# A change to a kernel

A Trainium2 kernel in Tile for eight cores. Each change is traced through the code before it is run; then its result is given, and at the end why.

## The inputs

From the reference program:

~~~python
kernel_name = 'mk_vit_tower_d1_tok_img512_r4_b1c55b'
~~~

The reference program's inputs, by name, type and shape, before any split over the cores:

~~~text
x: bfloat16 [64, 3, 224, 224]
L0_tok_W: bfloat16 [128, 2352]
L0_tok_b: bfloat16 [128]
L0_tok_class_token: bfloat16 [1, 128]
L0_tok_pos_embed: bfloat16 [65, 128]
L0_attn_Wx: bfloat16 [512, 128]
L0_attn_bx: bfloat16 [512]
L0_attn_Wfx: bfloat16 [512, 128]
L0_attn_bfx: bfloat16 [512]
L0_attn_Wslice: bfloat16 [32, 64]
L0_attn_bslice: bfloat16 [32]
L0_attn_Wq: bfloat16 [64, 64]
L0_attn_Wk: bfloat16 [64, 64]
L0_attn_Wv: bfloat16 [64, 64]
L0_attn_Wout: bfloat16 [128, 512]
L0_attn_bout: bfloat16 [128]
L0_attn_temperature: bfloat16 [1, 8, 1, 1]
L0_ffn_Wq: bfloat16 [128, 128]
L0_ffn_bq: bfloat16 [128]
L0_ffn_Wk: bfloat16 [128, 128]
L0_ffn_bk: bfloat16 [128]
L0_ffn_Wv: bfloat16 [128, 128]
L0_ffn_bv: bfloat16 [128]
L0_ffn_Wo: bfloat16 [128, 128]
L0_ffn_bo: bfloat16 [128]
L0_ffn_g1: bfloat16 [128]
L0_ffn_beta1: bfloat16 [128]
L0_ffn_g2: bfloat16 [128]
L0_ffn_beta2: bfloat16 [128]
L0_ffn_Wg: bfloat16 [128, 8]
L0_ffn_bg: bfloat16 [8]
L0_ffn_W1: bfloat16 [8, 128, 512]
L0_ffn_b1: bfloat16 [8, 512]
L0_ffn_W2: bfloat16 [8, 512, 128]
L0_ffn_b2: bfloat16 [8, 128]
~~~

## The kernel

This version passes the check below. Lines that stand in the diff are not repeated here, as marked.

~~~python
import concourse.bass as bass
import concourse.tile as tile
from concourse import mybir
BF = mybir.dt.bfloat16
F32 = mybir.dt.float32
ALU = mybir.AluOpType
AF = mybir.ActivationFunctionType
AX = mybir.AxisListType.X
PSUM = bass.MemoryType.PSUM
EPS = 1e-5
def input_shard_spec():
    return {"x": (("core_a", "core_b", "hbm"), None, None, None)}
def kernel(tc, ins, outs):
# ... lines 14 to 45 stand in the diff
            eng.dma_start(out=t[:], in_=src)
            return t
        pos = load("pos", [N, 128], ins["L0_tok_pos_embed"][:, :], G)
        VR = ctile([19, 128], BF, "VR")
        vecs = ["L0_tok_b", "L0_tok_class_token", "L0_attn_bout", "L0_ffn_bq", "L0_ffn_bk", "L0_ffn_bv",
# ... lines 51 to 74 stand in the diff
        b1 = load("b1", [8, 512], ins["L0_ffn_b1"][:, :], G)
        b2 = load("b2", [8, 128], ins["L0_ffn_b2"][:, :], G)
        W1 = ctile([128, 8, 512], BF, "W1")
        W2 = ctile([128, 8, 4, 128], BF, "W2")
        for e in range(0, 8, 4):
# ... lines 80 to 92 stand in the diff
        V.memset(One[:], 1.0)
        row0 = ctile([128, N], BF, "row0")
        V.memset(row0[:], 0.0)
        V.memset(row0[0:1, :], 1.0)
        epsc = ctile([128, 1], F32, "epsc")
        V.memset(epsc[:], EPS)
        hm = ctile([128, 8, N], BF, "hm")
        G.memset(hm[:], 1.0)
        G.affine_select(out=hm[:], in_=hm[:], compare_op=ALU.is_ge, fill=0.0, base=0,
                        pattern=[[-16, 8], [0, N]], channel_multiplier=1)
        G.affine_select(out=hm[:], in_=hm[:], compare_op=ALU.is_ge, fill=0.0, base=15,
                        pattern=[[16, 8], [0, N]], channel_multiplier=-1)
        Irep = ctile([N, N, 8], BF, "Irep")
# ... lines 106 to 112 stand in the diff
        Wv_ = W[:].rearrange("p (r s) -> p r s", s=56)
        for k0 in range(0, 56, 8):
            tp = bank([128, 8, 128], BF, "tpW")
            for k in range(8):
                src = Wv_[:, :, k0 + k]
                T.transpose(tp[0:64, k], src, I[:])
                T.transpose(tp[64:128, k], src, I[:])
            if (k0 // 8) % 2:
                V.tensor_copy(out=WT[:, k0:k0 + 8], in_=tp[:])
            else:
                S.copy(out=WT[:, k0:k0 + 8], in_=tp[:])
        tpp = bank([128, 128], BF, "tpp")
        T.transpose(tpp[:, 0:N], pos[:], I[0:N, 0:N])
        T.transpose(tpp[:, 66:85], VR[:], I[0:19, 0:19])
        posT = ctile([128, N], F32, "posT")
        V.tensor_copy(out=posT[:], in_=tpp[:, 0:N])
        col = ctile([128, 19], F32, "col")
        V.tensor_copy(out=col[:], in_=tpp[:, 66:85])
        colb = ctile([128, 19], BF, "colb")
        V.tensor_copy(out=colb[:], in_=tpp[:, 66:85])
        C_tokb, C_cls, C_bout, C_bq, C_bk, C_bv, C_bo, C_g1, C_be1, C_g2, C_be2 = [col[:, i:i + 1] for i in range(11)]
        hcls = ctile([128, 1], F32, "hcls")
        V.tensor_tensor(out=hcls[:], in0=C_cls, in1=posT[:, 0:1], op=ALU.mult)
        tps = bank([128, 32], BF, "tps")
        T.transpose(tps[:], WS2[:], I[0:32, 0:32])
        BDs = ctile([128, 64], BF, "BDs")
        V.memset(BDs[:], 0.0)
        V.tensor_copy(out=BDs[0:64, 0:32], in_=tps[0:64, :])
        V.tensor_copy(out=BDs[64:128, 32:64], in_=tps[64:128, :])
        rtemp = ctile([128, 8], F32, "rtemp")
        V.reciprocal(out=rtemp[:], in_=temp[:])
        GI = ctile([128, 384], BF, "GI")
        gps = bank([128, 256], F32, "gps")
        for a in range(4):
            T.matmul(gps[:, 64 * a:64 * a + 64], lhsT=Wx[:, a], rhs=BDs[:], start=True, stop=True)
        V.tensor_tensor(out=GI[:, 0:256].rearrange("p (h m) -> p h m", h=8),
                        in0=gps[:].rearrange("p (h m) -> p h m", h=8),
                        in1=rtemp[:][:, :, None].to_broadcast([128, 8, 32]), op=ALU.mult)
        V.tensor_copy(out=GI[:, 256:384], in_=I[:])
        g0p = bank([1, 256], F32, "g0p")
        for a in range(4):
            T.matmul(g0p[:, 64 * a:64 * a + 64], lhsT=colb[:, 11 + a:12 + a], rhs=BDs[:], start=True, stop=True)
        g0 = ctile([128, 256], BF, "g0")
        V.memset(g0[:], 0.0)
        g0f = ctile([1, 256], F32, "g0f")
        V.tensor_tensor(out=g0f[:].rearrange("p (h m) -> p h m", h=8), in0=g0p[:].rearrange("p (h m) -> p h m", h=8),
                        in1=bsl[:][:, None, :].to_broadcast([1, 8, 32]), op=ALU.add)
        V.tensor_tensor(out=g0[0:1, :].rearrange("p (h m) -> p h m", h=8),
                        in0=g0f[:].rearrange("p (h m) -> p h m", h=8),
                        in1=rtemp[0:1, :][:, :, None].to_broadcast([1, 8, 32]), op=ALU.mult)
        rs = ctile([128, 4], F32, "rs")
        V.tensor_reduce(out=rs[:], in_=Wfx[:], axis=AX, op=ALU.add)
        cc = ctile([128, 4], F32, "cc")
        V.tensor_tensor(out=cc[:], in0=col[:, 15:19], in1=rs[:], op=ALU.subtract)
        V.tensor_scalar(out=cc[:], in0=cc[:], scalar1=1.0 / 128, scalar2=None, op0=ALU.mult)
        F = ctile([128, 4, 128], BF, "F")
        V.tensor_tensor(out=F[:], in0=Wfx[:], in1=cc[:][:, :, None].to_broadcast([128, 4, 128]), op=ALU.add)
        btp = bank([128, 128], F32, "btp")
        T.matmul(btp[:], lhsT=BD["Wk"][:], rhs=BD["Wq"][:], start=True, stop=True)
        BT2 = ctile([128, 128], BF, "BT2")
        S.activation(out=BT2[:], in_=btp[:], func=AF.Copy, scale=0.125)
        bfp = bank([128, 512], F32, "bfp")
        T.matmul(bfp[:], lhsT=BT2[:], rhs=F[:].rearrange("p a d -> p (a d)"), start=True, stop=True)
        BFw = ctile([128, 4, 128], BF, "BFw")
        S.copy(out=BFw[:].rearrange("p a d -> p (a d)"), in_=bfp[:])
        wop = bank([128, 4, 128], BF, "wop")
        for a in range(4):
            T.transpose(wop[:, a], Wout[:, 128 * a:128 * a + 128], I[:])
        WoT = ctile([128, 4, 128], BF, "WoT")
        S.copy(out=WoT[:], in_=wop[:])
        vop = bank([128, 512], F32, "vop")
        T.matmul(vop[:], lhsT=BD["Wv"][:], rhs=WoT[:].rearrange("p a d -> p (a d)"), start=True, stop=True)
        VO = ctile([128, 4, 128], BF, "VO")
        S.copy(out=VO[:].rearrange("p a d -> p (a d)"), in_=vop[:])
        Mh = ctile([128, 2, 4, 128], BF, "Mh")
        Ch = ctile([128, 2, 4, 128], BF, "Ch")
        for r in range(2):
            mp = bank([128, 4, 128], F32, "mp")
            cp_ = bank([128, 4, 128], F32, "cp_")
            for a in range(4):
                T.matmul(mp[:, a], lhsT=F[64 * r:64 * r + 64, a], rhs=BFw[64 * r:64 * r + 64, a], start=True, stop=True)
            for a in range(4):
                T.matmul(cp_[:, a], lhsT=F[64 * r:64 * r + 64, a], rhs=VO[64 * r:64 * r + 64, a], start=True, stop=True)
            V.tensor_copy(out=Mh[:, r], in_=mp[:])
            S.copy(out=Ch[:, r], in_=cp_[:])
        bop = bank([128, 1], F32, "bop")
        T.matmul(bop[:], lhsT=FW["Wo"][:], rhs=colb[:, 5:6], start=True, stop=True)
        bo2 = ctile([128, 1], F32, "bo2")
# ... lines 201 to 468 stand in the diff
~~~

## The check

Each version is built for the chip and then run in the instruction-level simulator with its race detector on. The run must end, and the outputs must be finite and agree with the reference within bounds. A version can fail by a data race, a semaphore race, a deadlock, NaN or inf, wrong values, a read of memory that it has not written, or a refusal by the build. The simulator fills memory that was never written with NaN and refuses most reads of bytes that still belong to an earlier tile. Tile gives a tile its slot at its first write; tiles of one tag take their slots in the order in which the code first writes them, while other ready work may be reordered; a deadlock over slots is found when the kernel is built.

## Change 1, to the kernel above

~~~diff
--- before.py
+++ after.py
@@ -14,32 +14,37 @@
     nc = tc.nc
     V, S, G, T, SP = nc.vector, nc.scalar, nc.gpsimd, nc.tensor, nc.sync
     out = outs[0]
-    NG, GB = 2, 4
     N = 65
-    TG = GB * N
     x = ins["x"]
-    with tc.tile_pool(name="const", bufs=1) as cp, tc.tile_pool(name="work", bufs=2) as wp, \
-            tc.tile_pool(name="ps", bufs=4, space=PSUM) as ps1, \
-            tc.tile_pool(name="ps2", bufs=2, space=PSUM) as ps2:
+    with tc.tile_pool(name="const", bufs=1) as cp, tc.tile_pool(name="work", bufs=4) as wp, \
+            tc.tile_pool(name="moe", bufs=2) as qp_, tc.tile_pool(name="ps", bufs=8, space=PSUM) as ps1:
         def bank(shape, dt=F32, name="bank"):
             return ps1.tile(shape, dt, name=name, tag="b1")
-        def bank2(shape, dt=F32, name="bank2"):
-            return ps2.tile(shape, dt, name=name, tag="b2")
         def ctile(shape, dt, name):
             return cp.tile(shape, dt, name=name)
+        S.preload_act_table_set("natural_log_exp_and_others")
+        I = ctile([128, 128], BF, "I")
+        V.memset(I[:], 0.0)
+        G.affine_select(out=I[:], in_=I[:], compare_op=ALU.not_equal, fill=1.0, base=0, pattern=[[-1, 128]],
+                        channel_multiplier=1)
+        BD = {}
+        for nm in ("Wq", "Wk", "Wv"):
+            BD[nm] = ctile([128, 128], BF, "BD" + nm)
+            V.memset(BD[nm][:], 0.0)
         W = ctile([128, 64 * 56], BF, "Wtok")
         SP.dma_start(out=W[:, 0:1176], in_=ins["L0_tok_W"][:, 0:1176])
         S.dma_start(out=W[:, 1176:2352], in_=ins["L0_tok_W"][:, 1176:2352])
-        xt = ctile([128, GB, 8, 448], BF, "xt")
+        V.memset(W[:, 2352:], 0.0)
+        xt = ctile([128, 4, 8, 448], BF, "xt")
         q = 0
         engs = [SP, S, G]
-        for b in range(GB):
+        for b in range(4):
             for c in range(3):
-                for g in range(NG):
+                for g in range(2):
                     p0 = 64 * g + 14 * c
                     engs[q % 3].dma_start(
                         out=xt[p0:p0 + 14, b],
-                        in_=x[g * GB + b, c].rearrange("(h i k) w -> i h (k w)", i=14, k=2))
+                        in_=x[g * 4 + b, c].rearrange("(h i k) w -> i h (k w)", i=14, k=2))
                     q += 1
         def load(name, shape, src, eng):
             t = ctile(shape, BF, name)
@@ -51,24 +56,21 @@
                 "L0_ffn_bo", "L0_ffn_g1", "L0_ffn_beta1", "L0_ffn_g2", "L0_ffn_beta2"]
         for i, v in enumerate(vecs):
             src = ins[v][:, :] if v.endswith("token") else ins[v][:].rearrange("(a d) -> a d", a=1)
-            [G, SP][i % 2].dma_start(out=VR[i:i + 1, :], in_=src)
+            [G, SP, S][i % 3].dma_start(out=VR[i:i + 1, :], in_=src)
         SP.dma_start(out=VR[11:15, :], in_=ins["L0_attn_bx"][:].rearrange("(a d) -> a d", a=4))
-        SP.dma_start(out=VR[15:19, :], in_=ins["L0_attn_bfx"][:].rearrange("(a d) -> a d", a=4))
-        Wx = load("Wx", [128, 4, 128], ins["L0_attn_Wx"][:, :].rearrange("(a p) d -> p a d", p=128), SP)
-        Wfx = load("Wfx", [128, 4, 128], ins["L0_attn_Wfx"][:, :].rearrange("(a p) d -> p a d", p=128), SP)
-        Wout = load("Wout", [128, 512], ins["L0_attn_Wout"][:, :], SP)
+        S.dma_start(out=VR[15:19, :], in_=ins["L0_attn_bfx"][:].rearrange("(a d) -> a d", a=4))
         WS2 = ctile([32, 128], BF, "WS2")
         for i in range(2):
             G.dma_start(out=WS2[:, 64 * i:64 * i + 64], in_=ins["L0_attn_Wslice"][:, :])
-        bsl = load("bsl", [1, 32], ins["L0_attn_bslice"][:].rearrange("(a d) -> a d", a=1), G)
+        Wx = load("Wx", [128, 4, 128], ins["L0_attn_Wx"][:, :].rearrange("(a p) d -> p a d", p=128), SP)
         temp = load("temp", [128, 8],
                     ins["L0_attn_temperature"][:, :, :, :].rearrange("a h b c -> (a b c) h").to_broadcast([128, 8]), G)
-        BD = {}
-        for nm in ("Wq", "Wk", "Wv"):
-            BD[nm] = ctile([128, 128], BF, "BD" + nm)
-            G.memset(BD[nm][:], 0.0)
+        bsl = load("bsl", [1, 32], ins["L0_attn_bslice"][:].rearrange("(a d) -> a d", a=1), G)
+        Wfx = load("Wfx", [128, 4, 128], ins["L0_attn_Wfx"][:, :].rearrange("(a p) d -> p a d", p=128), S)
+        for nm, e in (("Wq", SP), ("Wk", S), ("Wv", G)):
             for i in range(2):
-                G.dma_start(out=BD[nm][64 * i:64 * i + 64, 64 * i:64 * i + 64], in_=ins["L0_attn_" + nm][:, :])
+                e.dma_start(out=BD[nm][64 * i:64 * i + 64, 64 * i:64 * i + 64], in_=ins["L0_attn_" + nm][:, :])
+        Wout = load("Wout", [128, 512], ins["L0_attn_Wout"][:, :], SP)
         FW = {nm: load("F" + nm, [128, 128], ins["L0_ffn_" + nm][:, :], SP) for nm in ("Wq", "Wk", "Wv", "Wo")}
         Wg = load("Wg", [128, 8], ins["L0_ffn_Wg"][:, :], G)
         bg = load("bg", [N, 8], ins["L0_ffn_bg"][:].rearrange("(a e) -> a e", a=1).to_broadcast([N, 8]), G)
@@ -80,13 +82,10 @@
             SP.dma_start(out=W1[:, e:e + 4], in_=ins["L0_ffn_W1"][e:e + 4].rearrange("e d f -> d e f"))
             SP.dma_start(out=W2[:, e:e + 4].rearrange("p e c o -> p e (c o)"),
                          in_=ins["L0_ffn_W2"][e:e + 4].rearrange("e (p c) o -> p e (c o)", c=4))
-        I = ctile([128, 128], BF, "I")
-        V.memset(I[:], 0.0)
-        G.affine_select(out=I[:], in_=I[:], compare_op=ALU.not_equal, fill=1.0, base=0, pattern=[[-1, 128]],
-                        channel_multiplier=1)
-        V.memset(W[:, 2352:], 0.0)
         Cm = ctile([128, 128], BF, "Cm")
         V.tensor_scalar(out=Cm[:], in0=I[:], scalar1=-1.0 / 128, scalar2=None, op0=ALU.add)
+        Cf = ctile([128, 128], F32, "Cf")
+        V.tensor_copy(out=Cf[:], in_=Cm[:])
         On = ctile([128, 128], BF, "On")
         V.memset(On[:], 1.0 / 128)
         One = ctile([128, 128], BF, "One")
@@ -106,7 +105,7 @@
         V.tensor_copy(out=Irep[:], in_=I[0:N, 0:N][:, :, None].to_broadcast([N, N, 8]))
         selE = ctile([8, 8, 128], BF, "selE")
         V.tensor_copy(out=selE[:], in_=I[0:8, 0:8][:, :, None].to_broadcast([8, 8, 128]))
-        rank = ctile([N, GB, 8], F32, "rank")
+        rank = ctile([N, 4, 8], F32, "rank")
         for e in range(8):
             V.memset(rank[:, :, e], float(8 - e))
         WT = ctile([128, 56, 128], BF, "WT")
@@ -201,268 +200,308 @@
         V.tensor_tensor(out=bo2[:], in0=bop[:], in1=C_bo, op=ALU.add)
         bq4 = ctile([128, 1], F32, "bq4")
         V.tensor_scalar(out=bq4[:], in0=C_bq, scalar1=0.25, scalar2=None, op0=ALU.mult)
-        xTs = [ctile([N, GB, 129], BF, "xT%d" % g) for g in range(NG)]
-        Vau = [ctile([N, GB, 8, 17], BF, "Vau%d" % g) for g in range(NG)]
-        BDa = [ctile([128, 2 * GB, 128], BF, "BDa%d" % g) for g in range(NG)]
-        for g in range(NG):
+        xTs = [ctile([N, 2, 129], BF, "xT%d" % g) for g in range(4)]
+        Vau = [ctile([N, 2, 8, 17], BF, "Vau%d" % g) for g in range(4)]
+        BDa = [ctile([128, 4, 128], BF, "BDa%d" % g) for g in range(4)]
+        for g in range(4):
             G.memset(xTs[g][:], 1.0)
             G.memset(Vau[g][:], 1.0)
             G.memset(BDa[g][:], 0.0)
-        pt = [bank([128, GB * 64], F32, "pt") for g in range(NG)]
-        for k in range(56):
-            for g in range(NG):
-                kk, j = divmod(k, 28)
-                rhs = xt[64 * g:64 * g + 42].rearrange("p b h (k w j) -> p (b h) k w j", k=2, j=28)[:, :, kk, :, j]
-                T.matmul(pt[g][:], lhsT=WT[64 * g:64 * g + 42, k], rhs=rhs, start=(k == 0), stop=(k == 55))
-        def layernorm(src, out_ap, eng=V):
-            xc = bank([128, TG], F32, "xc")
-            T.matmul(xc[:], lhsT=Cm[:], rhs=src, start=True, stop=True)
-            sq = wp.tile([128, TG], BF, name="sq")
+        def bc(ap, shape):
+            return ap.to_broadcast(shape)
+        def layernorm(src, width, out_ap, wide=False):
+            xc = bank([128, width], F32, "xc")
+            T.matmul(xc[:], lhsT=Cf[:] if wide else Cm[:], rhs=src, start=True, stop=True)
+            sq = wp.tile([128, width], BF, name="sq")
             S.activation(out=sq[:], in_=xc[:], func=AF.Square)
-            vr = bank([128, TG], F32, "vr")
+            yield
+            vr = bank([128, width], F32, "vr")
             T.matmul(vr[:], lhsT=On[:], rhs=sq[:], start=True, stop=True)
-            lv = wp.tile([128, TG], F32, name="lv")
+            lv = wp.tile([128, width], F32, name="lv")
             S.activation(out=lv[:], in_=vr[:], func=AF.Ln, bias=epsc[:])
-            rt = wp.tile([128, TG], F32, name="rt")
+            rt = wp.tile([128, width], F32, name="rt")
             S.activation(out=rt[:], in_=lv[:], func=AF.Exp, scale=-0.5)
+            yield
             V.tensor_tensor(out=out_ap, in0=xc[:], in1=rt[:], op=ALU.mult)
-        outT = ctile([104, 5, 128], BF, "outT")
-        fin = ctile([128, NG * TG], BF, "fin")
-        for g in range(NG):
-            hf = wp.tile([128, GB, N], F32, name="hf")
-            V.scalar_tensor_tensor(out=hf[:, :, 1:N], in0=pt[g][:].rearrange("p (b n) -> p b n", b=GB), scalar=C_tokb,
-                                   in1=posT[:, 1:N][:, None, :].to_broadcast([128, GB, 64]), op0=ALU.add, op1=ALU.mult)
-            V.tensor_copy(out=hf[:, :, 0:1], in_=hcls[:][:, None, :].to_broadcast([128, GB, 1]))
-            hb = wp.tile([128, TG], BF, name="hb")
-            V.tensor_copy(out=hb[:], in_=hf[:].rearrange("p b n -> p (b n)"))
-            xl = wp.tile([128, GB, N], BF, name="xl")
-            layernorm(hb[:], xl[:].rearrange("p b n -> p (b n)"))
+        flat = lambda t: t[:].rearrange("p b n -> p (b n)")
+        def attention(g, pt, tq, h1):
+            hf = wp.tile([128, 2, N], F32, name="hf")
+            V.scalar_tensor_tensor(out=hf[:, :, 1:N], in0=pt[:].rearrange("p (b n) -> p b n", b=2), scalar=C_tokb,
+                                   in1=bc(posT[:, 1:N][:, None, :], [128, 2, 64]), op0=ALU.add, op1=ALU.mult)
+            V.tensor_copy(out=hf[:, :, 0:1], in_=bc(hcls[:][:, None, :], [128, 2, 1]))
+            yield
+            xl = wp.tile([128, 2, N], BF, name="xl")
+            yield from layernorm(flat(hf), 2 * N, flat(xl), wide=True)
+            yield
             xT = xTs[g]
-            w = wp.tile([N, GB, 256], BF, name="w")
-            ZT = wp.tile([128, GB, 256], BF, name="ZT")
-            for b0 in range(0, GB, 2):
-                lg = bank2([N, 2, 512], F32, "lg")
-                for i in range(2):
-                    T.matmul(lg[:, i, 0:384], lhsT=xl[:, b0 + i], rhs=GI[:], start=True, stop=False)
-                    T.matmul(lg[:, i, 0:256], lhsT=row0[:], rhs=g0[:], start=False, stop=True)
-                lgv = lg[:, :, 0:256].rearrange("p i (h m) -> p i h m", h=8)
-                nm = wp.tile([N, 2, 8], F32, name="nm")
-                V.tensor_reduce(out=nm[:], in_=lgv, axis=AX, op=ALU.max)
-                e0 = wp.tile([N, 2, 8, 32], F32, name="e0")
-                V.tensor_tensor(out=e0[:], in0=lgv, in1=nm[:][:, :, :, None].to_broadcast([N, 2, 8, 32]),
-                                op=ALU.subtract)
-                S.activation(out=xT[:, b0:b0 + 2, 0:128], in_=lg[:, :, 256:384], func=AF.Copy, bias=1.0)
-                e1 = wp.tile([N, 2, 8, 32], BF, name="e1")
-                S.activation(out=e1[:], in_=e0[:], func=AF.Exp)
-                sm = wp.tile([N, 16], F32, name="sm")
-                V.tensor_reduce(out=sm[:], in_=e1[:].rearrange("p i h m -> p (i h) m"), axis=AX, op=ALU.add)
-                V.reciprocal(out=sm[:], in_=sm[:])
-                V.tensor_tensor(out=w[:, b0:b0 + 2].rearrange("p i (h m) -> p (i h) m", h=8),
-                                in0=e1[:].rearrange("p i h m -> p (i h) m"),
-                                in1=sm[:][:, :, None].to_broadcast([N, 16, 32]), op=ALU.mult)
-                zp = bank2([128, 2, 512], F32, "zp")
-                for i in range(2):
-                    for hf_ in range(2):
-                        T.matmul(zp[:, i, 129 * hf_:129 * hf_ + 129], lhsT=w[:, b0 + i, 128 * hf_:128 * hf_ + 128],
-                                 rhs=xT[:, b0 + i], start=True, stop=True)
-                zv = zp[:, :, 0:258].rearrange("p i (f d) -> p i f d", f=2)
-                rz = wp.tile([128, 2, 2], F32, name="rz")
-                V.tensor_scalar(out=rz[:], in0=zv[:, :, :, 128], scalar1=1e-5, scalar2=None, op0=ALU.add)
+            w = wp.tile([N, 2, 256], BF, name="w")
+            lgs = []
+            for i in range(2):
+                lg = bank([N, 384], F32, "lg")
+                lgs.append(lg)
+                T.matmul(lg[:], lhsT=xl[:, i], rhs=GI[:], start=True, stop=False)
+                T.matmul(lg[:, 0:256], lhsT=row0[:], rhs=g0[:], start=False, stop=True)
+                nm = wp.tile([N, 8], BF, name="nm%d" % i)
+                V.tensor_reduce(out=nm[:], in_=lg[:, 0:256].rearrange("p (h m) -> p h m", h=8), axis=AX, op=ALU.max,
+                                negate=True)
+                T.matmul(lg[:, 0:256].rearrange("p (h m) -> p h m", h=8), lhsT=I[0:N, 0:N],
+                         rhs=bc(nm[:][:, :, None], [N, 8, 32]), start=False, stop=True, skip_group_check=True)
+            yield
+            for i in range(2):
+                lg = lgs[i]
+                e1 = wp.tile([N, 8, 32], BF, name="e1%d" % i)
+                S.activation(out=e1[:].rearrange("p h m -> p (h m)"), in_=lg[:, 0:256], func=AF.Exp)
+                S.activation(out=xT[:, i, 0:128], in_=lg[:, 256:384], func=AF.Copy, bias=1.0)
+                sm = wp.tile([N, 8], F32, name="sm%d" % i)
+                V.tensor_reduce(out=sm[:], in_=e1[:], axis=AX, op=ALU.add)
+                rs_ = wp.tile([N, 8], F32, name="rs%d" % i)
+                V.reciprocal(out=rs_[:], in_=sm[:])
+                G.tensor_tensor(out=w[:, i].rearrange("p (h m) -> p h m", h=8), in0=e1[:],
+                                in1=bc(rs_[:][:, :, None], [N, 8, 32]), op=ALU.mult)
+            yield
+            zn = wp.tile([128, 4, 128], BF, name="zn")
+            for i in range(2):
+                zp = bank([128, 2, 129], F32, "zp")
+                for f in range(2):
+                    T.matmul(zp[:, f], lhsT=w[:, i, 128 * f:128 * f + 128], rhs=xT[:, i], start=True, stop=True)
+                rz = wp.tile([128, 2], F32, name="rz%d" % i)
+                V.tensor_scalar(out=rz[:], in0=zp[:, :, 128], scalar1=1e-5, scalar2=None, op0=ALU.add)
                 V.reciprocal(out=rz[:], in_=rz[:])
-                zn = wp.tile([128, 2, 2, 128], BF, name="zn")
-                V.tensor_tensor(out=zn[:], in0=zv[:, :, :, 0:128],
-                                in1=rz[:][:, :, :, None].to_broadcast([128, 2, 2, 128]), op=ALU.mult)
-                ztp = bank([128, 4, 128], BF, "ztp")
-                for i in range(2):
-                    for f in range(2):
-                        T.transpose(ztp[:, 2 * i + f], zn[:, i, f], I[:])
-                S.copy(out=ZT[:, b0:b0 + 2].rearrange("p i (f m) -> p (i f) m", f=2), in_=ztp[:])
-            wT = wp.tile([128, GB, 2, N], BF, name="wT")
-            wtp = bank([128, 2 * GB, 66], BF, "wtp")
-            for b in range(GB):
                 for f in range(2):
-                    T.transpose(wtp[:, 2 * b + f, 0:N], w[:, b, 128 * f:128 * f + 128], I[0:N, 0:N])
-            S.copy(out=wT[:].rearrange("p b f n -> p (b f) n"), in_=wtp[:, :, 0:N])
-            UT = wp.tile([128, 8, GB, 32], BF, name="UT")
-            for h0 in range(0, 8, 4):
-                up = bank([128, 4, GB, 32], F32, "up")
-                for h in range(h0, h0 + 4):
-                    T.matmul(up[:, h - h0], lhsT=Mh[:, h % 2, h // 2], rhs=ZT[:, :, 32 * h:32 * h + 32], start=True,
-                             stop=True)
-                S.copy(out=UT[:, h0:h0 + 4], in_=up[:])
-            sp_ = bank([128, 2 * GB, 32], F32, "sp")
-            for b in range(GB):
+                    S.activation(out=zn[:, 2 * i + f], in_=zp[:, f, 0:128], func=AF.Copy, scale=rz[:, f:f + 1])
+            yield
+            ztp = bank([128, 4, 128], BF, "ztp")
+            for k in range(4):
+                T.transpose(ztp[:, k], zn[:, k], I[:])
+            ZT = wp.tile([128, 2, 256], BF, name="ZT")
+            V.tensor_copy(out=ZT[:].rearrange("p i m -> p (i m)"), in_=ztp[:].rearrange("p i m -> p (i m)"))
+            wtp = bank([128, 4, 66], BF, "wtp")
+            for i in range(2):
+                for f in range(2):
+                    T.transpose(wtp[:, 2 * i + f, 0:N], w[:, i, 128 * f:128 * f + 128], I[0:N, 0:N])
+            wT = wp.tile([128, 4, N], BF, name="wT")
+            S.copy(out=wT[:], in_=wtp[:, :, 0:N])
+            yield
+            up = bank([128, 8, 2, 32], F32, "up")
+            for h in range(8):
+                T.matmul(up[:, h], lhsT=Mh[:, h % 2, h // 2], rhs=ZT[:, :, 32 * h:32 * h + 32], start=True, stop=True)
+            UT = wp.tile([128, 8, 2, 32], BF, name="UT")
+            S.copy(out=UT[:], in_=up[:])
+            vp = bank([128, 4, 128], F32, "vp")
+            for i in range(4):
+                b, f = divmod(i, 2)
+                for j in range(4):
+                    h = 4 * f + j
+                    T.matmul(vp[32 * j:32 * j + 32, i], lhsT=ZT[:, b, 32 * h:32 * h + 32], rhs=Ch[:, h % 2, h // 2],
+                             start=True, stop=True)
+            VP = wp.tile([128, 4, 128], BF, name="VP")
+            V.tensor_copy(out=VP[:], in_=vp[:])
+            yield
+            sp_ = bank([128, 4, 32], F32, "sp")
+            for b in range(2):
                 for h in range(8):
                     j = h % 4
                     T.matmul(sp_[32 * j:32 * j + 32, 2 * b + h // 4], lhsT=UT[:, h, b],
                              rhs=ZT[:, b, 32 * h:32 * h + 32], start=True, stop=True)
-            VP = wp.tile([128, 2 * GB, 128], BF, name="VP")
-            for i0 in range(0, 2 * GB, 4):
-                vp = bank([128, 4, 128], F32, "vp")
-                for i in range(i0, i0 + 4):
-                    b, f = divmod(i, 2)
-                    for j in range(4):
-                        h = 4 * f + j
-                        T.matmul(vp[32 * j:32 * j + 32, i - i0], lhsT=ZT[:, b, 32 * h:32 * h + 32],
-                                 rhs=Ch[:, h % 2, h // 2], start=True, stop=True)
-                V.tensor_copy(out=VP[:, i0:i0 + 4], in_=vp[:])
-            nm2 = wp.tile([128, 2 * GB], F32, name="nm2")
-            V.tensor_reduce(out=nm2[:], in_=sp_[:], axis=AX, op=ALU.max)
-            e2 = wp.tile([128, 2 * GB, 32], F32, name="e2")
-            V.tensor_tensor(out=e2[:], in0=sp_[:], in1=nm2[:][:, :, None].to_broadcast([128, 2 * GB, 32]),
-                            op=ALU.subtract)
-            e3 = wp.tile([128, 2 * GB, 32], BF, name="e3")
-            S.activation(out=e3[:], in_=e2[:], func=AF.Exp)
-            et = wp.tile([128, 2 * GB, 32], BF, name="et")
+            nm2 = wp.tile([128, 4], BF, name="nm2")
+            V.tensor_reduce(out=nm2[:], in_=sp_[:], axis=AX, op=ALU.max, negate=True)
+            T.matmul(sp_[:], lhsT=I[:], rhs=bc(nm2[:][:, :, None], [128, 4, 32]), start=False, stop=True,
+                     skip_group_check=True)
+            yield
+            e3 = wp.tile([128, 4, 32], BF, name="e3")
+            S.activation(out=e3[:], in_=sp_[:], func=AF.Exp)
+            et = wp.tile([128, 4, 32], BF, name="et")
             V.transpose(out=et[:], in_=e3[:])
-            s2 = wp.tile([128, 2 * GB], F32, name="s2")
-            V.tensor_reduce(out=s2[:], in_=e3[:], axis=AX, op=ALU.add)
-            V.reciprocal(out=s2[:], in_=s2[:])
             bda = BDa[g]
             for j in range(4):
                 V.tensor_copy(out=bda[32 * j:32 * j + 32, :, 32 * j:32 * j + 32], in_=et[32 * j:32 * j + 32])
-            Pm = wp.tile([128, 2 * GB, 128], BF, name="Pm")
-            for i0 in range(0, 2 * GB, 4):
-                pp = bank([128, 4, 128], F32, "pp")
-                for i in range(i0, i0 + 4):
-                    T.matmul(pp[:, i - i0], lhsT=bda[:, i], rhs=VP[:, i], start=True, stop=True)
-                V.tensor_tensor(out=Pm[:, i0:i0 + 4], in0=pp[:],
-                                in1=s2[:, i0:i0 + 4][:, :, None].to_broadcast([128, 4, 128]), op=ALU.mult)
-            op_ = bank([128, GB, N], F32, "op")
-            for b in range(GB):
+            s2 = wp.tile([128, 4], F32, name="s2")
+            V.tensor_reduce(out=s2[:], in_=e3[:], axis=AX, op=ALU.add)
+            V.reciprocal(out=s2[:], in_=s2[:])
+            yield
+            pp = bank([128, 4, 128], F32, "pp")
+            for i in range(4):
+                T.matmul(pp[:, i], lhsT=bda[:, i], rhs=VP[:, i], start=True, stop=True)
+            Pm = wp.tile([128, 4, 128], BF, name="Pm")
+            V.tensor_tensor(out=Pm[:], in0=pp[:], in1=bc(s2[:][:, :, None], [128, 4, 128]), op=ALU.mult)
+            yield
+            op_ = bank([128, 2, N], F32, "op")
+            for b in range(2):
                 for f in range(2):
-                    T.matmul(op_[:, b], lhsT=Pm[:, 2 * b + f], rhs=wT[:, b, f], start=(f == 0), stop=(f == 1))
-            h1 = wp.tile([128, TG], F32, name="h1")
-            V.scalar_tensor_tensor(out=h1[:], in0=op_[:].rearrange("p b n -> p (b n)"), scalar=C_bout,
-                                   in1=hf[:].rearrange("p b n -> p (b n)"), op0=ALU.add, op1=ALU.add)
-            h1b = wp.tile([128, TG], BF, name="h1b")
-            V.tensor_copy(out=h1b[:], in_=h1[:])
-            x2 = wp.tile([128, GB, N], BF, name="x2")
-            x2f = x2[:].rearrange("p b n -> p (b n)")
-            layernorm(h1b[:], x2f)
-            qp = bank([128, TG], F32, "qp")
-            T.matmul(qp[:], lhsT=FW["Wq"][:], rhs=x2f, start=True, stop=True)
-            qT = wp.tile([128, GB, N], BF, name="qT")
-            S.activation(out=qT[:].rearrange("p b n -> p (b n)"), in_=qp[:], func=AF.Identity, bias=bq4[:], scale=0.25)
-            kp = bank([128, TG], F32, "kp")
-            T.matmul(kp[:], lhsT=FW["Wk"][:], rhs=x2f, start=True, stop=True)
-            kT = wp.tile([128, GB, N], BF, name="kT")
-            S.activation(out=kT[:].rearrange("p b n -> p (b n)"), in_=kp[:], func=AF.Identity, bias=C_bk)
-            vp2 = bank([N, GB, 128], F32, "vp2")
-            for b in range(GB):
+                    T.matmul(op_[:, b], lhsT=Pm[:, 2 * b + f], rhs=wT[:, 2 * b + f], start=(f == 0), stop=(f == 1))
+            V.scalar_tensor_tensor(out=h1[:], in0=flat(op_), scalar=C_bout, in1=flat(hf), op0=ALU.add, op1=ALU.add)
+            yield
+            x2 = wp.tile([128, 2, N], BF, name="x2")
+            x2f = flat(x2)
+            yield from layernorm(h1[:], 2 * N, x2f, wide=True)
+            yield
+            qk = bank([128, 2, 2 * N], F32, "qk")
+            T.matmul(qk[:, 0], lhsT=FW["Wq"][:], rhs=x2f, start=True, stop=True)
+            T.matmul(qk[:, 1], lhsT=FW["Wk"][:], rhs=x2f, start=True, stop=True)
+            qT = wp.tile([128, 2, N], BF, name="qT")
+            S.activation(out=flat(qT), in_=qk[:, 0], func=AF.Identity, bias=bq4[:], scale=0.25)
+            kT = wp.tile([128, 2, N], BF, name="kT")
+            S.activation(out=flat(kT), in_=qk[:, 1], func=AF.Identity, bias=C_bk)
+            vp2 = bank([N, 2, 128], F32, "vp2")
+            for b in range(2):
                 T.matmul(vp2[:, b], lhsT=x2[:, b], rhs=FW["Wv"][:], start=True, stop=True)
             va = Vau[g]
-            for b in range(GB):
-                S.copy(out=va[:, b, :, 0:16], in_=vp2[:, b].rearrange("p (h d) -> p h d", h=8))
-            qb = wp.tile([128, GB, 8, N], BF, name="qb", tag="big1")
-            for b in range(GB):
-                V.tensor_tensor(out=qb[:, b], in0=qT[:, b][:, None, :].to_broadcast([128, 8, N]), in1=hm[:],
-                                op=ALU.mult)
-            PT = wp.tile([N, GB, 8, N], BF, name="PT", tag="big2")
-            for b in range(GB):
-                sc = bank2([N, 2, 512], F32, "sc")
+            S.copy(out=va[:].rearrange("p b h d -> p (b h) d")[:, :, 0:16],
+                   in_=vp2[:].rearrange("p b (h d) -> p (b h) d", h=8))
+            qb = wp.tile([128, 2, 8, N], BF, name="qb")
+            V.tensor_tensor(out=qb[:], in0=bc(qT[:][:, :, None, :], [128, 2, 8, N]),
+                            in1=bc(hm[:][:, None], [128, 2, 8, N]), op=ALU.mult)
+            yield
+            PT = wp.tile([N, 2, 8, N], BF, name="PT")
+            av = bank([N, 2, 136], F32, "av")
+            for b in range(2):
+                nm3 = wp.tile([N, 2, 4], BF, name="nm3%d" % b)
+                for f in range(2):
+                    sc = bank([N, 4, N], F32, "sc")
+                    for h in range(4):
+                        T.matmul(sc[:, h], lhsT=qb[:, b, 4 * f + h], rhs=kT[:, b], start=True, stop=True)
+                    V.tensor_reduce(out=nm3[:, f], in_=sc[:], axis=AX, op=ALU.max, negate=True)
+                dg = wp.tile([N, N, 8], BF, name="dg%d" % b)
+                V.tensor_tensor(out=dg[:], in0=Irep[:],
+                                in1=bc(nm3[:].rearrange("p f h -> p (f h)")[:, None, :], [N, N, 8]), op=ALU.mult)
+                yield
+                for f in range(2):
+                    st = bank([N, 4, N], F32, "st")
+                    T.matmul(st[:].rearrange("p h n -> p (h n)"), lhsT=kT[:, b],
+                             rhs=qb[:, b, 4 * f:4 * f + 4].rearrange("p h n -> p (h n)"), start=True, stop=False)
+                    T.matmul(st[:], lhsT=One[0:N, 0:N], rhs=dg[:].rearrange("p q h -> p h q")[:, 4 * f:4 * f + 4],
+                             start=False, stop=True)
+                    S.activation(out=PT[:, b, 4 * f:4 * f + 4], in_=st[:], func=AF.Exp)
+                yield
                 for h in range(8):
-                    T.matmul(sc[:, h // 4, N * (h % 4):N * (h % 4) + N], lhsT=qb[:, b, h], rhs=kT[:, b], start=True,
-                             stop=True)
-                nm3 = wp.tile([N, 2, 4], BF, name="nm3")
-                V.tensor_reduce(out=nm3[:], in_=sc[:, :, 0:4 * N].rearrange("p f (h k) -> p f h k", h=4), axis=AX,
-                                op=ALU.max, negate=True)
-                dg = wp.tile([N, N, 8], BF, name="dg")
-                V.tensor_tensor(out=dg[:], in0=Irep[:],
-                                in1=nm3[:].rearrange("p f h -> p (f h)")[:, None, :].to_broadcast([N, N, 8]),
-                                op=ALU.mult)
-                st = bank2([N, 2, 512], F32, "st")
-                for f in range(2):
-                    T.matmul(st[:, f, 0:4 * N], lhsT=kT[:, b],
-                             rhs=qb[:, b, 4 * f:4 * f + 4].rearrange("p h n -> p (h n)"), start=True, stop=False)
-                    T.matmul(st[:, f, 0:4 * N].rearrange("p (h n) -> p h n", h=4), lhsT=One[0:N, 0:N],
-                             rhs=dg[:].rearrange("p q h -> p h q")[:, 4 * f:4 * f + 4], start=False, stop=True)
-                S.activation(out=PT[:, b].rearrange("p (f h) n -> p f (h n)", f=2), in_=st[:, :, 0:4 * N], func=AF.Exp)
-            av = bank2([N, 2, 512], F32, "av")
-            for b in range(GB):
-                for h in range(8):
-                    o = (b % 2) * 136 + 17 * h
-                    T.matmul(av[:, b // 2, o:o + 17], lhsT=PT[:, b, h], rhs=va[:, b, h], start=True, stop=True)
-            avv = av[:, :, 0:272].rearrange("p c (b h d) -> p c (b h) d", b=2, h=8)
-            ra = wp.tile([N, 2, 16], F32, name="ra")
-            V.reciprocal(out=ra[:], in_=avv[:, :, :, 16])
-            ctx = wp.tile([N, GB, 128], BF, name="ctx")
-            V.tensor_tensor(out=ctx[:].rearrange("p (c b) (h d) -> p c (b h) d", c=2, h=8), in0=avv[:, :, :, 0:16],
-                            in1=ra[:][:, :, :, None].to_broadcast([N, 2, 16, 16]), op=ALU.mult)
-            ctp = bank([128, GB, 66], BF, "ctp")
-            for b in range(GB):
+                    T.matmul(av[:, b, 17 * h:17 * h + 17], lhsT=PT[:, b, h], rhs=va[:, b, h], start=True, stop=True)
+                yield
+            avv = av[:].rearrange("p b (h d) -> p (b h) d", h=8)
+            ra = wp.tile([N, 16], F32, name="ra")
+            V.reciprocal(out=ra[:], in_=avv[:, :, 16])
+            ctx = wp.tile([N, 2, 128], BF, name="ctx")
+            V.tensor_tensor(out=ctx[:].rearrange("p b (h d) -> p (b h) d", h=8), in0=avv[:, :, 0:16],
+                            in1=bc(ra[:][:, :, None], [N, 16, 16]), op=ALU.mult)
+            yield
+            ctp = bank([128, 2, 66], BF, "ctp")
+            for b in range(2):
                 T.transpose(ctp[:, b, 0:N], ctx[:, b], I[0:N, 0:N])
-            ctT = wp.tile([128, GB, N], BF, name="ctT")
-            S.copy(out=ctT[:], in_=ctp[:, :, 0:N])
-            sa = bank([128, TG], F32, "sa")
-            T.matmul(sa[:], lhsT=FW["Wo"][:], rhs=ctT[:].rearrange("p b n -> p (b n)"), start=True, stop=True)
-            y1 = wp.tile([128, TG], BF, name="y1")
+            ctT = wp.tile([128, 2, N], BF, name="ctT")
+            V.tensor_copy(out=ctT[:], in_=ctp[:, :, 0:N])
+            sa = bank([128, 2 * N], F32, "sa")
+            T.matmul(sa[:], lhsT=FW["Wo"][:], rhs=flat(ctT), start=True, stop=True)
+            y1 = wp.tile([128, 2 * N], BF, name="y1")
             V.scalar_tensor_tensor(out=y1[:], in0=sa[:], scalar=bo2[:], in1=x2f, op0=ALU.add, op1=ALU.add)
-            xn = wp.tile([128, TG], F32, name="xn")
-            layernorm(y1[:], xn[:])
-            t = wp.tile([128, GB, N], BF, name="t")
-            tf = t[:].rearrange("p b n -> p (b n)")
-            V.tensor_scalar(out=tf, in0=xn[:], scalar1=C_g1, scalar2=C_be1, op0=ALU.mult, op1=ALU.add)
-            gp = bank([N, GB, 8], F32, "gp")
-            for b in range(GB):
+            yield
+            xn = wp.tile([128, 2 * N], F32, name="xn")
+            yield from layernorm(y1[:], 2 * N, xn[:])
+            V.tensor_scalar(out=tq, in0=xn[:], scalar1=C_g1, scalar2=C_be1, op0=ALU.mult, op1=ALU.add)
+        TQ = 4 * N
+        W1v = W1[:].rearrange("p e (f c) -> p e c f", c=4)
+        b1v = b1[:].rearrange("p (f c) -> p c f", c=4)
+        def experts(t, y2):
+            tf = flat(t)
+            gp = bank([N, 4, 8], F32, "gp")
+            for b in range(4):
                 T.matmul(gp[:, b], lhsT=t[:, b], rhs=Wg[:], start=True, stop=True)
-            gl = wp.tile([N, GB, 8], F32, name="gl")
-            V.tensor_tensor(out=gl[:], in0=gp[:], in1=bg[:][:, None, :].to_broadcast([N, GB, 8]), op=ALU.add)
-            gm = wp.tile([N, GB], F32, name="gm")
+            gl = qp_.tile([N, 4, 8], F32, name="gl")
+            V.tensor_tensor(out=gl[:], in0=gp[:], in1=bc(bg[:][:, None, :], [N, 4, 8]), op=ALU.add)
+            gm = qp_.tile([N, 4], F32, name="gm")
             V.tensor_reduce(out=gm[:], in_=gl[:], axis=AX, op=ALU.max)
-            ge = wp.tile([N, GB, 8], F32, name="ge")
-            V.tensor_tensor(out=ge[:], in0=gl[:], in1=gm[:][:, :, None].to_broadcast([N, GB, 8]), op=ALU.is_ge)
+            ge = qp_.tile([N, 4, 8], F32, name="ge")
+            V.tensor_tensor(out=ge[:], in0=gl[:], in1=bc(gm[:][:, :, None], [N, 4, 8]), op=ALU.is_ge)
             V.tensor_tensor(out=ge[:], in0=ge[:], in1=rank[:], op=ALU.mult)
-            V.tensor_reduce(out=gm[:], in_=ge[:], axis=AX, op=ALU.max)
-            oh = wp.tile([N, GB, 8], BF, name="oh")
-            V.tensor_tensor(out=oh[:], in0=ge[:], in1=gm[:][:, :, None].to_broadcast([N, GB, 8]), op=ALU.is_equal)
-            ohp = bank([8, GB, 66], BF, "ohp")
-            for b in range(GB):
+            gm2 = qp_.tile([N, 4], F32, name="gm2")
+            V.tensor_reduce(out=gm2[:], in_=ge[:], axis=AX, op=ALU.max)
+            oh = qp_.tile([N, 4, 8], BF, name="oh")
+            V.tensor_tensor(out=oh[:], in0=ge[:], in1=bc(gm2[:][:, :, None], [N, 4, 8]), op=ALU.is_equal)
+            yield
+            ohp = bank([8, 4, 66], BF, "ohp")
+            for b in range(4):
                 T.transpose(ohp[:, b, 0:N], oh[:, b], I[0:N, 0:N])
-            ohT = wp.tile([8, TG], BF, name="ohT")
-            V.tensor_copy(out=ohT[:].rearrange("p (b n) -> p b n", b=GB), in_=ohp[:, :, 0:N])
-            mk = wp.tile([128, 8, TG], BF, name="mk")
+            ohT = qp_.tile([8, TQ], BF, name="ohT")
+            V.tensor_copy(out=ohT[:].rearrange("p (b n) -> p b n", b=4), in_=ohp[:, :, 0:N])
+            yield
+            mk = qp_.tile([128, 8, TQ], BF, name="mk")
+            te = qp_.tile([128, 8, TQ], BF, name="te")
             for e in range(8):
-                mp_ = bank([128, TG], F32, "mkp")
+                mp_ = bank([128, TQ], F32, "mkp")
                 T.matmul(mp_[:], lhsT=selE[:, e], rhs=ohT[:], start=True, stop=True)
                 S.copy(out=mk[:, e], in_=mp_[:])
-            te = wp.tile([128, 8, TG], BF, name="te", tag="big1")
-            V.tensor_tensor(out=te[:], in0=mk[:], in1=tf[:, None, :].to_broadcast([128, 8, TG]), op=ALU.mult)
-            hT = wp.tile([128, 4, TG], BF, name="hT")
-            W1v = W1[:].rearrange("p e (f c) -> p e c f", c=4)
-            b1v = b1[:].rearrange("p (f c) -> p c f", c=4)
+                if e % 4 == 3:
+                    V.tensor_tensor(out=te[:, e - 3:e + 1], in0=mk[:, e - 3:e + 1],
+                                    in1=bc(tf[:, None, :], [128, 4, TQ]), op=ALU.mult)
+                    yield
+            hT = qp_.tile([128, 4, TQ], BF, name="hT")
             for c in range(4):
-                hp = bank([128, TG], F32, "hp")
+                hp = bank([128, TQ], F32, "hp")
                 T.matmul(hp[:], lhsT=b1v[:, c], rhs=ohT[:], start=True, stop=False)
                 for e in range(8):
                     T.matmul(hp[:], lhsT=W1v[:, e, c], rhs=te[:, e], start=False, stop=(e == 7))
                 S.activation(out=hT[:, c], in_=hp[:], func=AF.Gelu)
-            ym = wp.tile([128, 8, TG], BF, name="ym", tag="big2")
+                yield
+            ym = qp_.tile([128, 8, TQ], BF, name="ym")
             for e in range(8):
-                yp = bank([128, TG], F32, "yp")
+                yp = bank([128, TQ], F32, "yp")
                 for c in range(4):
                     T.matmul(yp[:], lhsT=W2[:, e, c], rhs=hT[:, c], start=(c == 0), stop=(c == 3))
                 V.tensor_tensor(out=ym[:, e], in0=yp[:], in1=mk[:, e], op=ALU.mult)
-            mo = bank([128, TG], F32, "mo")
+                if e % 2:
+                    yield
+            mo = bank([128, TQ], F32, "mo")
             T.matmul(mo[:], lhsT=b2[:], rhs=ohT[:], start=True, stop=False)
             for e in range(8):
                 T.matmul(mo[:], lhsT=I[:], rhs=ym[:, e], start=False, stop=(e == 7))
-            y2 = wp.tile([128, TG], BF, name="y2")
             V.tensor_tensor(out=y2[:], in0=mo[:], in1=tf, op=ALU.add)
-            xm = wp.tile([128, TG], F32, name="xm")
-            layernorm(y2[:], xm[:])
+        def interleave(gens):
+            gens = list(gens)
+            while gens:
+                for g_ in list(gens):
+                    try:
+                        next(g_)
+                    except StopIteration:
+                        gens.remove(g_)
+        pts = []
+        for s in range(2):
+            pt = [bank([128, 128], F32, "pt") for g in range(2)]
+            pts += pt
+            for k in range(56):
+                for g in range(2):
+                    kk, j = divmod(k, 28)
+                    rhs = xt[64 * g:64 * g + 42, 2 * s:2 * s + 2].rearrange(
+                        "p b h (k w j) -> p (b h) k w j", k=2, j=28)[:, :, kk, :, j]
+                    T.matmul(pt[g][:], lhsT=WT[64 * g:64 * g + 42, k], rhs=rhs, start=(k == 0), stop=(k == 55))
+        tqs = [ctile([128, 4, N], BF, "tq%d" % i) for i in range(2)]
+        h1s = [ctile([128, 2 * N], F32, "h1%d" % i) for i in range(4)]
+        interleave(attention(p, pts[p], tqs[p // 2][:, 2 * (p % 2):2 * (p % 2) + 2].rearrange("p b n -> p (b n)"),
+                             h1s[p]) for p in range(4))
+        y2s = [ctile([128, TQ], BF, "y2%d" % i) for i in range(2)]
+        interleave(experts(tqs[i], y2s[i]) for i in range(2))
+        outT = ctile([N, 4, 2, 128], BF, "outT")
+        def finish(i):
+            xm = qp_.tile([128, TQ], F32, name="xm")
+            yield from layernorm(y2s[i][:], TQ, xm[:])
             V.tensor_scalar(out=xm[:], in0=xm[:], scalar1=C_g2, scalar2=C_be2, op0=ALU.mult, op1=ALU.add)
-            V.tensor_tensor(out=fin[:, g * TG:(g + 1) * TG], in0=xm[:], in1=h1[:], op=ALU.add)
-        fv = fin[:].rearrange("p (t s) -> p s t", s=5)
-        ft = bank([104, 5, 128], BF, "ft")
-        for s in range(5):
-            T.transpose(ft[:, s], fv[:, s], I[:])
-        V.tensor_copy(out=outT[:], in_=ft[:])
-        every = ctile([104, 8, 640], BF, "every")
-        mine = outT[:].rearrange("p s d -> p (s d)")
+            fin = qp_.tile([128, TQ], BF, name="fin")
+            ft = bank([N, 4, 128], BF, "ft")
+            for k in range(2):
+                V.tensor_tensor(out=fin[:, 2 * N * k:2 * N * k + 2 * N], in0=xm[:, 2 * N * k:2 * N * k + 2 * N],
+                                in1=h1s[2 * i + k][:], op=ALU.add)
+                fv = fin[:, 2 * N * k:2 * N * k + 2 * N].rearrange("p (t s) -> p s t", s=2)
+                for s in range(2):
+                    T.transpose(ft[:, 2 * k + s], fv[:, s], I[:])
+            yield
+            V.tensor_copy(out=outT[:, 2 * i:2 * i + 2].rearrange("p k s d -> p (k s) d"), in_=ft[:])
+        interleave(finish(i) for i in range(2))
+        every = ctile([N, 8, 1024], BF, "every")
+        mine = outT[:].rearrange("p k s d -> p (k s d)")
         with tc.collective(replica_groups=[list(range(8))], shared_outs=[every[:]], sems=1) as cc_:
             (recv,) = cc_.sems
             cc_.remote_dma_broadcast_einops(every[:], mine, remote_sem=recv, repeat="R p f -> S p R f")
             cc_.wait_inc(recv, 16, acquire=[every[:]])
-        ov = out[:, :, :].rearrange("b n d -> (b n d)").rearrange("(r p f) -> p r f", r=8, p=104)
-        SP.dma_start(out=ov, in_=every[:])
+        ov = out[:, :, :].rearrange("(r g s b) n d -> r g s (b n d)", r=8, g=2, s=2)
+        for s in range(2):
+            for g in range(2):
+                k = 2 * s + g
+                [SP, S][k % 2].dma_start(out=ov[:, g, s].rearrange("r (p f) -> p r f", p=N),
+                                         in_=every[:, :, 256 * k:256 * k + 256])
~~~

### Trace

1. The hunks, in order.
 - Pools: `work` goes from `bufs=2` to `bufs=4`, a new SBUF pool `moe` has `bufs=2`, and PSUM becomes one tag `b1` with `bufs=8` where there were 4 single banks and 2 double tiles.
 - Loads: `I`, `BD` and the memset of `W` move up, DMAs are spread over three queues, and an activation table preload is added.
 - Constants: a new fp32 `Cf`; `rank` keeps its shape.
 - Main body: four attention generators of two images each (`xTs`, `Vau`, `BDa` per generator) and two `experts` generators of four images each. The maximum is now added into PSUM by a matmul with `start=False` (`lg`, `sp_`). New const tiles `tqs`, `h1s`, `y2s`.
 - End: `finish`, `outT` as `[N, 4, 2, 128]`, `every` as `[N, 8, 1024]`, four output DMAs.

2. Early loads. `V.memset(W[:, 2352:], 0.0)` and the two DMAs into columns 0:2352 cover all 3584 columns of `W`. `I` is memset and then selected before `Cm` reads it. `BD` is memset before its block DMAs, and Tile orders those writes. These close.

3. PSUM sizes per partition: `up` is 8*2*32*4 = 2048 bytes, `vp` and `pp` 2048, `lg` 1536, `qk` 1040, `av` 1088, `zp` 1032, and the expert banks 1040. Every tile fits one 2 KiB bank, and eight slots are the eight banks.

4. Could the eight slots deadlock? In the first layernorm the four generators write four `xc`, then four `vr`: eight banks. The `vr` banks end with `lv`, and the `xc` banks with the multiply, before any later tile is needed. Then eight `lg` are written, and the next round only reads them. `zp` is written and evacuated inside one round. `av` has its first write after the `st` round, so four `av` are held while the `b=1` round uses the other four slots for `sc` and `st`; each of those ends with its own reduce or exp. The held tiles and the tiles they wait on never need more than the eight slots at once, so this closes.

5. `lg` accumulation. `T.matmul(lg[:], ..., start=True, stop=False)` sets the bits of all 384 columns, the row0 matmul adds, and the `nm` matmul with `start=False` adds again. With `lhsT=I[0:N, 0:N]` the value at row n, head h is the negated maximum of that row and head. No other start falls in that bank in between, so it is right.

6. `sp_` accumulation is different. For j=0, the starts are at (b,h) = (0,0), (0,4), (1,0), (1,4), columns blocks 0, 1, 2, 3, all in partitions 0:32 of one bank and all with `start=True`. The Trainium skill's PSUM page states that such a matmul clears the written bits of the whole bank on the quadrants it writes, leaving data. After (1,4) only block 3 has its bits set. The `nm2` matmul with `start=False` therefore adds on block 3 and overwrites blocks 0, 1, 2 with the negated maximum. There `e3` is constant over 32 entries, and the normalised attention becomes uniform. This is a value fault; whether it exceeds the bounds depends on input magnitudes that are not printed.

7. SBUF space. The passing code is added up first as a calibration, in bytes per partition.
 - Work tiles, one copy: LN and hidden 4680; `w`, `ZT` 4096; `nm`, `e0`, `e1`, `sm` 3200; `rz`, `zn` 1040; `wT`, `UT`, `VP` 5136; second softmax 2112; `Pm` 2048; `h1`, `h1b`, `x2`, `qT`, `kT` 3120; `big1`, `big2` 8320; `nm3` to `t` 4808; routing 872; `mk`, `hT`, `y2`, `xm` 7800. The sum is 47232, and twice that is 94464.
 - Const is about 111224 (itemised for the new version below). The total is about 205688, under the limit of about 208 KiB that the Trainium skill's SBUF page gives as usable.

8. New const tiles: `I`, `BD`, `W`, `xt` 256+768+7168+28672 = 36864; `pos`, `VR`, `WS2` 768; `Wx`, `Wfx`, `Wout`, `FW`, `temp`, `bsl` 4176; `Wg`, `bg`, `b1`, `b2` 1312; `W1`, `W2` 16384; `Cm`, `Cf`, `On`, `One` 1280; `row0`, `epsc` 134; `hm`, `Irep`, `selE`, `rank` 4256; `WT` 14336; `posT`, `col`, `colb`, `hcls`, `BDs`, `rtemp` 538; `GI`, `g0`, `g0f`, `rs`, `cc` 2336; `F`, `BT2`, `BFw`, `WoT`, `VO` 4352; `Mh`, `Ch` 4096; `bo2`, `bq4` 8; `xTs` 2064, `Vau` 2176, `BDa` 4096; `tqs`, `h1s`, `y2s` 4160; `outT` 2048; `every` 16384. The sum is 121768. Tiles with 65 partitions still reserve their bytes on all partitions.

9. New work tiles, one copy. `sq`, `lv`, `rt` are sized by their widest use, 260 columns in `finish`: 520+1040+1040. With `hf` 520 and `xl` 260 that is 3380. `w` 1024, the two `e1` 1024, small statistics 176, `zn` and `ZT` 2048, `wT` 520, `UT` and `VP` 2048, `e3` and `et` 512, `nm2` and `s2` 24, `Pm` 1024, `x2`, `qT`, `kT` 780, `qb` and `PT` 4160, two `dg` 2080, `nm3` and `ra` 96, `ctx` 512, `ctT` and `y1` 520, `xn` 520. The sum is 20448; four copies are 81792.

10. New `moe` tiles: routing 352, `ohT` 520, `mk`, `te`, `ym` 12480, `hT` 2080, `xm` 1040, `fin` 520: 16992, twice 33984.

11. Total: 121768 + 81792 + 33984 = 237544 bytes. That is about 24,700 above the usable size of about 208 KiB, and also above the 229376 bytes of physical memory. Could a miscount rescue it? Counting `sq`, `lv`, `rt` at 130 columns saves 5200, and merging the two `e1` and two `dg` saves 6208; 226136 remains, still over the usable size. Could the pools share space? One `with` opens `const`, `work` and `moe` together, and `bufs` slots are held per tag, so no.

12. Remaining places. `G.tensor_tensor` for `w` reads only SBUF (`e1`, `rs_`), which GpSimd may do. The `[N, 8, 1024]` `every` receives 1024 columns per rank, and the output DMAs take 256 per k with k = 2s+g; `outT[:, 2*i + k]` matches generator p = 2s'+..., since pt pairs are appended as s, then g. The indices close.

13. Ranking. The space overflow is met when the build places the pools, before any instruction runs, and does not depend on schedule. The `sp_` overwrite of step 6 would come only in a version that builds. The forecast is a refusal by the build for lack of SBUF, with wrong values as the second possibility if slots were placed more tightly than the sum assumes.

Verdict before the run: the build refuses it (chance of passing: 8 in 100).

### Result

The version was refused by the build.

~~~text
ValueError: Not enough space for pool "moe" with 33.375 kb per partition, max_allocated=0 in MemoryType.SB. There was 6.5625 kb per partition left
Pool allocated at kernel.py:26
~~~

## Trying a fix

Step 11 found it: "moe" asks 33.375 kb (34176 bytes padded) and 6.5625 kb (6720) is left, so 27456 bytes are missing; `xt`, dead after the patch matmuls, can lend its slot. Step 6's overwrite in `sp_` stands behind it and is mended too.

~~~diff
--- before.py
+++ after.py
@@ -36,5 +36,5 @@
         S.dma_start(out=W[:, 1176:2352], in_=ins["L0_tok_W"][:, 1176:2352])
         V.memset(W[:, 2352:], 0.0)
-        xt = ctile([128, 4, 8, 448], BF, "xt")
+        xt = cp.tile([128, 4, 8, 448], BF, name="xt", tag="xt")
         q = 0
         engs = [SP, S, G]
@@ -306,6 +306,5 @@
             nm2 = wp.tile([128, 4], BF, name="nm2")
             V.tensor_reduce(out=nm2[:], in_=sp_[:], axis=AX, op=ALU.max, negate=True)
-            T.matmul(sp_[:], lhsT=I[:], rhs=bc(nm2[:][:, :, None], [128, 4, 32]), start=False, stop=True,
-                     skip_group_check=True)
+            V.tensor_tensor(out=sp_[:], in0=sp_[:], in1=bc(nm2[:][:, :, None], [128, 4, 32]), op=ALU.add)
             yield
             e3 = wp.tile([128, 4, 32], BF, name="e3")
@@ -400,5 +399,6 @@
         W1v = W1[:].rearrange("p e (f c) -> p e c f", c=4)
         b1v = b1[:].rearrange("p (f c) -> p c f", c=4)
-        def experts(t, y2):
+        mt = cp.tile([128, 2, 28, TQ], BF, name="mt", tag="xt")
+        def experts(t, y2, m):
             tf = flat(t)
             gp = bank([N, 4, 8], F32, "gp")
@@ -423,6 +423,5 @@
             V.tensor_copy(out=ohT[:].rearrange("p (b n) -> p b n", b=4), in_=ohp[:, :, 0:N])
             yield
-            mk = qp_.tile([128, 8, TQ], BF, name="mk")
-            te = qp_.tile([128, 8, TQ], BF, name="te")
+            mk, te, hT, ym = m[:, 0:8], m[:, 8:16], m[:, 16:20], m[:, 20:28]
             for e in range(8):
                 mp_ = bank([128, TQ], F32, "mkp")
@@ -433,5 +432,4 @@
                                     in1=bc(tf[:, None, :], [128, 4, TQ]), op=ALU.mult)
                     yield
-            hT = qp_.tile([128, 4, TQ], BF, name="hT")
             for c in range(4):
                 hp = bank([128, TQ], F32, "hp")
@@ -441,5 +439,4 @@
                 S.activation(out=hT[:, c], in_=hp[:], func=AF.Gelu)
                 yield
-            ym = qp_.tile([128, 8, TQ], BF, name="ym")
             for e in range(8):
                 yp = bank([128, TQ], F32, "yp")
@@ -477,5 +474,5 @@
                              h1s[p]) for p in range(4))
         y2s = [ctile([128, TQ], BF, "y2%d" % i) for i in range(2)]
-        interleave(experts(tqs[i], y2s[i]) for i in range(2))
+        interleave(experts(tqs[i], y2s[i], mt[:, i]) for i in range(2))
         outT = ctile([N, 4, 2, 128], BF, "outT")
         def finish(i):
~~~

`mt` needs 29120 bytes where `xt` had 28672, so const grows by 448; "moe" falls to 5056 bytes against 6272 left, a margin of 1216. Its first write waits only for the last patch matmul on `xt`, which comes earlier. The in-place fp32 add keeps all four blocks of `sp_` whatever their written bits. The risk left is an unseen schedule, deadlock or value fault that the refusal hid. Chance of passing: 76 in 100.

The patched version passed the check.

The run confirms that the patched pools fit and that the outputs agree with the reference; it was not run on a chip. The patch cures the shortage. It gives up separate "moe" slots for `mk`, `te`, `hT`, `ym`, and the `nm2` matmul, whose replacement no run tested alone. "waits only for the last patch matmul on `xt`" is false: `S.copy(out=mk[:, e], in_=mp_[:])` also waits for its own matmul. `WT`'s slot is also dead by then.

## Why change 1 failed

Three SBUF pools, `const`, `work` and `moe`, are open together, and each reserves all the `bufs` slots of every tag, so their sums must fit one partition. The rule comes from the build's message; the Trainium skill's SBUF page puts the usable size near 208 KiB, which agrees. Before the change, `work` with `bufs=2`, no `moe` pool and a narrower `every` kept the sum under it.

On a chip. The build refuses this version, so no program exists and nothing reaches a chip.

The trace in hindsight. The forecast was right, by the right cause: steps 8 to 11 decided it. Step 7 is false in "routing 872". `gl` 128, `gm` 16, `ge` 128, `oh` 64 and `ohT` 520 make 856, so the sum is 47216, not 47232; the doubled sum is 94432, not 94464; and the total is 205656, not 205688. That calibration does not alter the verdict. The raw total of step 11 put the overflow at about 24,700, below the true shortage, likely because unpadded bytes were summed.

The result settles the space doubt. Step 6's second fault in `sp_` was never run: the refused version did not build, and the patched version replaces the `start=False` matmul by a `V.tensor_tensor` add in place. The refused version did not exercise steps 4 and 5; the patched version keeps the PSUM slots of step 4 and the `lg` accumulation of step 5, and its pass agrees with both.

To carry over. When a change raises a pool's `bufs`, opens a further pool and enlarges const tiles, sum all pools open at once against the usable bytes per partition, rounding each tile up to 32 bytes as this message's figure for `moe` shows.
